# A change to a kernel

A Trainium2 kernel in raw Bass. Each change is traced through the code before it is run; then its result is given, and at the end why.

## The inputs

From the reference program:

~~~python
kernel_name = 'mk_perceiver_d1_seqx_r8_88a35f'
~~~

The reference program's inputs, by name, type and shape:

~~~text
x: float32 [16, 64, 256]
ctx_2048: float32 [16, 128, 256]
itok_BxS_0_1023: int32 [16, 64]
L0_xattn_W_kvc: float32 [256, 64]
L0_xattn_W_dq: float32 [256, 96]
L0_xattn_W_uq: float32 [96, 2048]
L0_xattn_W_qr: float32 [96, 1024]
L0_xattn_W_uk: float32 [64, 2048]
L0_xattn_W_kr: float32 [64, 64]
L0_xattn_W_uv: float32 [64, 2048]
L0_xattn_W_o: float32 [2048, 256]
L0_attn_W_qkv: float32 [768, 256]
L0_attn_b_qkv: float32 [768]
L0_attn_W_out: float32 [256, 256]
L0_attn_b_out: float32 [256]
L0_ffn_router_w: float32 [256, 64]
L0_ffn_router_bias: float32 [64]
L0_ffn_wg: float32 [64, 256, 64]
L0_ffn_wu: float32 [64, 256, 64]
L0_ffn_wd: float32 [64, 64, 256]
L0_ffn_swg: float32 [2, 256, 256]
L0_ffn_swu: float32 [2, 256, 256]
L0_ffn_swd: float32 [2, 256, 256]
~~~

## The kernel

This version passes the check below. Parts that the changes do not touch are left out, as marked.

~~~python
from contextlib import ExitStack
import concourse.bass as bass
from concourse import mybir
ALU = mybir.AluOpType
ACT = mybir.ActivationFunctionType
F32 = mybir.dt.float32
BF16 = mybir.dt.bfloat16
I32 = mybir.dt.int32
U32 = mybir.dt.uint32
AX = mybir.AxisListType
P = 128
NB, LQ, D = 16, 64, 256
LK = 128
N = NB * LQ
NT = N // P
BT = P // LQ
DC = D // P
H, HD = 16, 128
KVC, QC, R = 64, 96, 64
# ... lines 20 to 27 left out
E, F, TOPK = 64, 64, 4
NSH, HS = 2, 256
CAP = P
SLOTS = N * TOPK
NBLK = (SLOTS + E * (CAP - 1)) // CAP
QB = 4
QBUF = 4
NQ = -(-NBLK // (QB * QBUF)) * QBUF
# ... lines 36 to 53 stand in the diff
    with stack:
        def sb(name, shape, dt=F32):
            return stack.enter_context(nc.sbuf_tensor(name, shape, dt))
        def sem(name):
            return stack.enter_context(nc.semaphore(name))
        x_sb = sb("x_sb", [P, NT, D])
# ... lines 60 to 79 left out
        big = sb("big", [P, 8192 + H * HD])
# ... lines 81 to 84 left out
        ident = sb("ident", [P, P])
        ones_f = sb("ones_f", [P, P])
# ... lines 87 to 96 left out
        e_iota = sb("e_iota", [P, E])
        half_neg = sb("half_neg", [P, 1])
        stats = sb("stats", [P, 3, 6])
        held = sb("held", [P, 1])
        mv = sb("mv", [P, 3, 2])
        rstd = sb("rstd", [P, 3, 2])
        rn = sb("rn", [P, D])
# ... lines 104 to 118 left out
        held_p = sb("held_p", [P, NT])
# ... lines 120 to 132 left out
        logit = sb("logit", [P, NT, E])
        biased = sb("biased", [P, E])
# ... lines 135 to 141 stand in the diff
        row_s = sb("row_s", [P, 3, NT])
        silu = sb("silu", [P, 2, 512])
        hid = sb("hid", [P, 2, 512])
        hidT = sb("hidT", [P, 2, 512])
        GW = 512 * DC
        shared = big[:, 0:3 * GW]
# ... lines 148 to 159 stand in the diff
        spare = uqk_flat
# ... lines 161 to 167 stand in the diff
                 ON[:, :, :, :].rearrange("p a b c -> p (a b c)")]
# ... lines 169 to 175 stand in the diff
        def bank(b):
# ... lines 177 to 184 stand in the diff
        got = [sem(f"got{k}") for k in range(GB)]
        ld_x, ld_ctx, ld_w1, ld_w2, ld_small, ld_late, st_out = (sem(n) for n in (
            "ld_x", "ld_ctx", "ld_w1", "ld_w2", "ld_small", "ld_late", "st_out"))
        zeroed, consts, masks, mask_step = (sem(n) for n in ("zeroed", "consts", "masks", "mask_step"))
        su_pe, su_ev = sem("su_pe"), sem("su_ev")
        names = """x_stat x_aggr x_veps x_rstd x_norm x_nT_pe x_nT x_ctxT_pe x_ctxT x_kvT_pe x_kvT
            x_qcT_pe x_qcT x_kr_pe x_krb x_kr x_kvn_pe x_kvn x_q_pe x_q x_qr_pe x_sin0 x_sin1 x_qn0 x_qn1 x_qt_pe0 x_qt_pe1 x_qt_pe2 x_qt_pe3 x_qt0 x_qt1 x_qt2 x_qt3
            x_s0_pe x_s1_pe x_mx0 x_mx1 x_sub0 x_sub1 x_exp0 x_exp1
            x_pl0_pe x_ph0_pe x_pl1_pe x_ph1_pe x_pl0 x_ph0 x_pl1 x_ph1
            x_o0_pe x_o1_pe x_rec0 x_rec1 x_on0 x_on1 x_ot0_pe x_ot1_pe x_ot0 x_ot1 x_y_pe x_res
# ... lines 195 to 201 stand in the diff
        def done(eng, name, t):
            if isinstance(t, int) and t < 0:
                return
            eng.wait_ge(S[name], t + 1)
        ZEROS = NBLK * CAP * D // P // ZW
# ... lines 207 to 221 left out
        SETUP = 8
        block = stack.enter_context(nc.Block())
# ... lines 224 to 230 stand in the diff
                    steps[(kind, what)](tiles[kind])
        def run_tiles(eng, steps):
            interleave(steps, 0, None, None)
            interleave(steps, 1, 0, None)
            with eng.Fori(2, NT) as t:
                interleave(steps, t, t - 1, t - 2)
            interleave(steps, None, NT - 1, NT - 2)
            interleave(steps, None, None, NT - 1)
        def halves(buf):
            return buf[:, 0:GW], buf[:, GW:2 * GW], buf[:, 2 * GW:3 * GW].rearrange("p (n d) -> p n d", d=D)
        def run_quads(eng, step):
# ... lines 242 to 246 left out
            for g in range(NQ - QBUF, NQ):
                step(g, g % QBUF, g // QBUF)
        def shared_hidden(eng, ops, u):
            k = u % 2
# ... lines 251 to 261 stand in the diff
            sp.dma_start(ctx_sb[:, :, :], ctxr[0]).then_inc(ld_ctx, 16)
            sp.dma_start(st_uqT, w_uqT).then_inc(ld_w1, 16)
            sp.dma_start(st_kuvT[:, 0, :, :], w_ukuvT[:, 0, :, :]).then_inc(ld_w1, 16)
            sp.dma_start(w_qr_sb[:, :], w_qr).then_inc(ld_w1, 16)
            sp.dma_start(st_kuvT[:, 1, :, :], w_ukuvT[:, 1, :, :]).then_inc(ld_late, 16)
            sp.dma_start(w_o_sb, w_o.rearrange("(h p) d -> p h d", p=HD)).then_inc(ld_late, 16)
            sp.dma_start(w_qkvT[:, :, :], w_qkv_T).then_inc(ld_late, 16)
            sp.dma_start(w_outT[:, :, :], w_out_T).then_inc(ld_late, 16)
            sp.dma_start(bqk_sb[:, :], b_qk).then_inc(ld_late, 16)
            sp.dma_start(bv_sb[:, :], b_v.rearrange("(o d) -> o d", o=1).to_broadcast([P, D])).then_inc(ld_late, 16)
            sp.dma_start(bout_sb[:, :], b_out.rearrange("(o d) -> o d", o=1).to_broadcast([P, D])).then_inc(ld_late, 16)
# ... lines 273 to 291 stand in the diff
                    done(sp, "q_xT_pe", g - QBUF)
                sp.dma_start(x_blk[k].rearrange("p (j d) -> p j d", j=QB),
                             xs.rearrange("(g j p) d -> g p j d", j=QB, p=P)[g]).then_inc(ld_tok[k], 16)
# ... lines 295 to 316 left out
        def _(pool):
# ... lines 318 to 322 left out
            g.memset(half_neg[:, :], -0.5).then_inc(zeroed, 1)
            g.memset(kv_nat[:, :, KVC:KVC + 1], 1.0).then_inc(consts, 1)
            g.memset(v_nat[:, :, 2 * SD:2 * SD + 1], 1.0).then_inc(consts, 1)
            g.iota(key_iota[:, :], pattern=[[1, LK]], base=0, channel_multiplier=0,
                   allow_small_or_imprecise_dtypes=True).then_inc(consts, 1)
# ... lines 328 to 336 stand in the diff
                            base=0, pattern=[[-1, P]], channel_multiplier=1).then_inc(consts, 1)
            for b in range(BT):
                g.affine_select(out=pick[:, b, :, :], in_=pick[:, b, :, :], compare_op=ALU.not_equal,
                                fill=1.0, base=-LQ * b, pattern=[[0, 2], [-1, LQ]],
                                channel_multiplier=1).then_inc(consts, 1)
            g.affine_select(out=causal[:, :, :], in_=causal[:, :, :], compare_op=ALU.is_ge,
                            fill=NEG, base=0, pattern=[[-LQ, BT], [-1, LQ]],
                            channel_multiplier=1).then_inc(consts, 1)
            g.affine_select(out=head_of[:, :], in_=ones_f[:, 0:P // SD], compare_op=ALU.is_ge,
                            fill=0.0, base=0, pattern=[[-SD, P // SD]],
                            channel_multiplier=1).then_inc(mask_step, 1)
            pool.wait_ge(mask_step, 1)
            g.affine_select(out=head_of[:, :], in_=head_of[:, :], compare_op=ALU.is_ge,
                            fill=0.0, base=SD - 1, pattern=[[SD, P // SD]],
                            channel_multiplier=-1).then_inc(consts, 1)
            def x_rstd(t):
                done(pool, "x_veps", t)
                g.tensor_tensor(rstd[:, 0, 1:2], rstd[:, 0, 0:1], half_neg[:, :], ALU.pow).then_inc(S["x_rstd"], 1)
            def x_qn(t):
# ... lines 356 to 358 left out
            def a_rstd(t):
                done(pool, "a_veps", t)
                g.tensor_tensor(rstd[:, 1, 1:2], rstd[:, 1, 0:1], half_neg[:, :], ALU.pow).then_inc(S["a_rstd"], 1)
            def a_qbd(t):
# ... lines 363 to 371 left out
            def a_resb(t):
# ... lines 373 to 375 left out
                if isinstance(t, int) and t == 0:
                    pool.wait_ge(ld_late, 16 * LATE)
                g.tensor_tensor(x_sb[:, t, :], x_sb[:, t, :], bout_sb[:, :], ALU.add).then_inc(S["a_resb"], 1)
# ... lines 379 to 399 stand in the diff
                               y_blk[k].rearrange("p (j d) -> p j d", j=QB)).then_inc(st_y[k], 16)
            run_quads(pool, store_quad)
            for k in range(QBUF):
                pool.wait_ge(st_y[k], 16 * (NQ // QBUF))
            for n in range(TOPK * NT):
                t, j = divmod(n, TOPK)
# ... lines 406 to 412 stand in the diff
            def turned_key_weights():
                dve.wait_ge(ld_w2, 48)
                v.tensor_scalar(w_kr_rot[:, 0:HALF], w_kr_sb[:, HALF:R], -1.0, None, ALU.mult).then_inc(masks, 1)
# ... lines 416 to 422 stand in the diff
                dist2 = rt_b[:, :, :].rearrange("p h r -> p (h r)").rearrange("p (t k) -> p t k", t=NT)
                v.tensor_tensor(dist, key_iota[:, :].unsqueeze(1).to_broadcast([P, NT, LK]),
                                seg_f[:, :].unsqueeze(2).to_broadcast([P, NT, LK]), ALU.subtract).then_inc(masks, 1)
                dve.wait_ge(masks, 4)
                v.tensor_scalar(dist2, dist, 0.0, NEG, ALU.is_gt, ALU.mult).then_inc(masks, 1)
                v.tensor_scalar(dist, dist, float(-LOOKBACK), NEG, ALU.is_lt, ALU.mult).then_inc(masks, 1)
# ... lines 429 to 431 left out
            def keep(n, formed):
                _, dst, src = formed
                dve.wait_ge(su_pe, n + 1)
                v.tensor_copy(dst, src).then_inc(su_ev, 1)
            def s_uvo(g):
# ... lines 437 to 464 left out
                v.tensor_copy(xnT[:, :, :], bank(1)[:, 0:DC * P].rearrange("p (c n) -> p c n", c=DC)).then_inc(S["x_nT"], 1)
# ... lines 466 to 468 left out
                v.tensor_copy(qcT[:, :], bank(3)[0:QC, 0:P]).then_inc(S["x_qcT"], 1)
# ... lines 470 to 511 left out
            def x_on(t, b):
                banks = ((1, 4), (3, 0))[b]
                done(dve, f"x_o{b}_pe", t)
                for n, k in enumerate(banks):
                    o = bank(k)[:, 0:4 * (KVC + 1)].rearrange("p (h c) -> p h c", h=4)
                    v.reciprocal(x_rec[:, b, 4 * n:4 * n + 4], o[:, :, KVC]).then_inc(S[f"x_rec{b}"], 1)
                dve.wait_ge(S[f"x_rec{b}"], 2 * t + 2)
                done(dve, f"x_ot{b}_pe", t - 1)
                for n, k in enumerate(banks):
                    o = bank(k)[:, 0:4 * (KVC + 1)].rearrange("p (h c) -> p h c", h=4)
                    last = v.tensor_tensor(ON[:, b, 4 * n:4 * n + 4, :], o[:, :, 0:KVC],
                                           x_rec[:, b, 4 * n:4 * n + 4].unsqueeze(2).to_broadcast([P, 4, KVC]), ALU.mult)
                last.then_inc(S[f"x_on{b}"], 1)
# ... lines 525 to 527 left out
                v.tensor_tensor(x_sb[:, t, :], x_sb[:, t, :], bank(4)[:, 0:D], ALU.add).then_inc(S["x_res"], 1)
# ... lines 529 to 535 left out
                v.tensor_copy(anT[:, :, :], bank(5)[:, 0:DC * P].rearrange("p (c n) -> p c n", c=DC)).then_inc(S["a_nT"], 1)
# ... lines 537 to 564 left out
            def a_res(t):
                done(dve, "a_y_pe", t)
                done(dve, "a_resb", t)
                v.tensor_tensor(x_sb[:, t, :], x_sb[:, t, :], bank(6)[:, 0:D], ALU.add).then_inc(S["a_res"], 1)
            def r_norm(t):
                def step(n, ins):
                    ins.then_inc(S["r_pick"], 1)
                    dve.wait_ge(S["r_pick"], PICKS * t + n)
                done(dve, "a_res", t)
                v.memset(held[:, :], 0.0)
                step(1, v.bn_stats(stats[:, 2, :], x_sb[:, t, :]))
                v.memset(held[:, :], 0.0)
                step(2, v.bn_aggr(mv[:, 2, :], stats[:, 2, :]))
# ... lines 578 to 584 stand in the diff
                def step(n, ins):
                    ins.then_inc(S["r_pick"], 1)
                    dve.wait_ge(S["r_pick"], PICKS * t + n)
                done(dve, "r_l_pe", t)
                if isinstance(t, int) and t == 0:
                    dve.wait_ge(ld_r, 32)
                    dve.wait_ge(su_ev, SETUP)
                logits_t = bank(7)[:, D:D + E]
                v.tensor_copy(logit[:, t, :], logits_t).then_inc(S["r_pick"], 1)
                step(6, v.tensor_tensor(biased[:, :], logits_t, rb_sb[:, :], ALU.add))
                v.memset(held[:, :], 0.0)
                step(7, v.max(top_v[:, :], biased[:, :]))
                v.memset(held[:, :], 0.0)
                step(8, v.max_index(top_i[:, :], top_v[:, :], biased[:, :]))
# ... lines 599 to 606 stand in the diff
                ("x", 6): x_kr, ("a", 3): a_v, ("x", 8): x_rope, ("a", 4.5): a_soft,
# ... lines 608 to 614 stand in the diff
                ins.then_inc(route, 1)
# ... lines 616 to 673 stand in the diff
                done(dve, "q_hT_pe", g - 1)
                up = bank(2).rearrange("p (j w f) -> p j w f", j=QB, w=2)[:, :, 1, :]
                v.tensor_tensor(hid_q, sil_q.unsqueeze(2).to_broadcast([P, QB, 2, F]),
                                up.unsqueeze(2).to_broadcast([P, QB, 2, F]), ALU.mult).then_inc(S["q_hid"], 1)
# ... lines 678 to 697 left out
        def _(act):
# ... lines 699 to 706 left out
            def x_ctxT(t):
                done(act, "x_ctxT_pe", t)
                done(act, "x_kvT_pe", t - 1)
                s.copy(ctxT[:, :, :, :], bank(0).rearrange("p (c b k) -> p c b k", c=DC, b=BT)).then_inc(S["x_ctxT"], 1)
            def x_kvT(t):
                done(act, "x_kvT_pe", t)
                done(act, "x_s1_pe", t - 1)
                s.copy(KK[0:KVC, :, :], bank(2)[0:KVC, 0:BT * LK].rearrange("p (b k) -> p b k", b=BT)).then_inc(S["x_kvT"], 1)
            def x_kvn(t):
# ... lines 716 to 722 stand in the diff
                done(act, "x_qt_pe3", t - 1)
                s.copy(QN[:, :, 0:KVC], ps[:, 2:4, :].rearrange("p a (h c) -> p (a h) c", c=KVC)).then_inc(S["x_q"], 1)
            def x_qt(t):
# ... lines 726 to 738 left out
            def x_ot(t, b):
                done(act, f"x_ot{b}_pe", t)
                done(act, "x_y_pe", t - 1)
                s.copy(OT[:, :, :, b, :], bank((1, 2)[b]).rearrange("p (k r q) -> p k r q", k=H // 4, r=2)).then_inc(S[f"x_ot{b}"], 1)
            def a_qk(t):
# ... lines 744 to 763 left out
            def a_ot(t):
                done(act, "a_ot_pe", t)
                done(act, "a_y_pe", t - 1)
                s.copy(aOT[:, :, :, :], bank(5)[:, 0:2 * P].rearrange("p (b r q) -> p r b q", b=BT, r=2)).then_inc(S["a_ot"], 1)
            def r_T(t):
                done(act, "r_T_pe", t)
                done(act, "r_l_pe", t - 1)
# ... lines 771 to 795 stand in the diff
                done(act, "q_up_pe", g - 1)
                s.copy(xT_q.rearrange("p (a n) -> p a n", a=2), ps[:, 0:2, :]).then_inc(S["q_xT"], 1)
            def quad(g, k, i):
                done(act, "q_up_pe", g)
                done(act, "q_hid", g - 1)
                gate = bank(2).rearrange("p (j w f) -> p j w f", j=QB, w=2)[:, :, 0, :]
                s.activation(sil_q, gate, ACT.Silu).then_inc(S["q_silu"], 1)
# ... lines 803 to 805 left out
            run_quads(act, quad)
# ... lines 807 to 813 stand in the diff
                for dst, a, b in formed[0]:
                    last = m.matmul(dst, a, b, start=True, stop=True)
                last.then_inc(su_pe, 1)
            def s_uvo(g):
# ... lines 818 to 823 left out
            def x_ctxT(t):
# ... lines 825 to 830 left out
            def x_nT(t):
# ... lines 832 to 836 left out
            def x_kvT(t):
# ... lines 838 to 888 left out
            def x_s(t, b):
                if b == 0:
                    done(pe, "x_kr", t)
                    if isinstance(t, int) and t == 0:
                        pe.wait_ge(masks, 7)
                for a in range(2):
                    if b == 0:
                        done(pe, f"x_qt{2 * a}", t)
                        done(pe, f"x_qt{2 * a + 1}", t)
                    for h in range(4):
                        p = 4 * a + h
                        m.matmul(bank(2 * b + a)[:, h * LK:(h + 1) * LK],
                                 QT[:, b, 2 * p:2 * p + 2, :], KK[:, b, :], start=(h == 0), stop=False,
                                 skip_group_check=True)
                    last = m.matmul(bank(2 * b + a), pick[:, b, :, :],
                                    neg_mask[:, t, :].unsqueeze(1).to_broadcast([P, 4, LK]),
                                    start=False, stop=True, skip_group_check=True)
                last.then_inc(S[f"x_s{b}_pe"], 1)
            def x_p(t, b):
                done(pe, f"x_exp{b}", t)
                if b == 1:
                    done(pe, "x_ph0", t)
                lo, hi = ((4, 0), (0, 2))[b]
                for name, k, p0 in ((f"x_pl{b}_pe", lo, 0), (f"x_ph{b}_pe", hi, 4)):
                    for h in range(4):
                        last = tr(bank(k)[:, h * P:(h + 1) * P], xp[:, b, p0 + h, :])
                    last.then_inc(S[name], 1)
            def x_o(t, b):
                done(pe, f"x_pl{b}", t)
                done(pe, f"x_ph{b}", t)
                w = KVC + 1
                for n, k in enumerate(((1, 4), (3, 0))[b]):
                    for h in range(4):
                        last = m.matmul(bank(k)[:, h * w:(h + 1) * w], xpT[:, b, 4 * n + h, :], kv_nat[:, b, :],
                                        start=True, stop=True)
                last.then_inc(S[f"x_o{b}_pe"], 1)
            def x_ot(t, b):
                done(pe, f"x_on{b}", t)
                for k in range(H // 4):
                    last = tr(bank((1, 2)[b])[:, k * P:(k + 1) * P], ON[:, b, 2 * k:2 * k + 2, :])
                last.then_inc(S[f"x_ot{b}_pe"], 1)
# ... lines 930 to 953 left out
            def a_v(t):
# ... lines 955 to 959 left out
            def a_s(t):
                pe.wait_ge(S["a_qbd"], 4 * t + 4)
                done(pe, "a_k", t)
                for b in range(BT):
                    for p in range(HPAIR):
                        c, h = divmod(2 * p, P // SD)
                        m.matmul(bank(5 + b)[:, p * LQ:(p + 1) * LQ], qbd[:, b, c, h:h + 2, :],
                                 kT[:, c, b * LQ:(b + 1) * LQ], start=(p == 0), stop=False,
                                 skip_group_check=True)
# ... lines 969 to 972 left out
            def a_p(t):
                done(pe, "a_exp", t)
                done(pe, "a_v", t)
                if not isinstance(t, int) or t > 0:
                    pe.wait_ge(S["r_pick"], PICKS * (t - 1) + 6)
# ... lines 978 to 980 left out
                    last.then_inc(S[name], 1)
# ... lines 982 to 987 stand in the diff
                    for p in range(HPAIR):
# ... lines 989 to 991 left out
            def a_ot(t):
# ... lines 993 to 996 left out
            def a_y(t):
                done(pe, "a_ot", t)
                for par in range(2):
                    last = m.matmul(bank(6)[:, 0:D], aOT[:, par, :, :], w_outT[:, par, :],
                                    start=(par == 0), stop=(par == 1))
                last.then_inc(S["a_y_pe"], 1)
            def r_T(t):
                pe.wait_ge(S["r_pick"], PICKS * t + 4)
                done(pe, "a_v", t + 1) if not (isinstance(t, int) and t == NT - 1) else None
                if isinstance(t, int) and t == 0:
                    pe.wait_ge(ld_r, 32)
                odd_even = rn[:, :].rearrange("p (n c) -> p c n", c=DC)
                for c in range(DC):
                    last = tr(bank(7)[:, c * P:(c + 1) * P], odd_even[:, c, :])
                last.then_inc(S["r_T_pe"], 1)
            def r_l(t):
                pe.wait_ge(S["r_T"], 2 * t + 2)
                for c in range(DC):
# ... lines 1015 to 1047 stand in the diff
                done(pe, "f_hid", u)
                done(pe, "f_hT", u - 1)
# ... lines 1050 to 1078 stand in the diff
            def turn_tokens(g, k, i):
                pe.wait_ge(ld_tok[k], 16 * (i + 1))
# ... lines 1081 to 1137 left out
    ins = np.concatenate([wg.reshape(E, P, DC, F), wu.reshape(E, P, DC, F)], axis=3).reshape(E, P, 2 * DC * F)
    down = wd.reshape(E, F, 2, D // 2).transpose(0, 2, 1, 3).reshape(E, P, D // 2)
# ... lines 1140 to 1143 left out
    turned = lambda w, width: w.reshape(width, H, HD).transpose(2, 1, 0)
# ... lines 1145 to 1176 left out
~~~

## The check

Each version is built for the chip and then run in the instruction-level simulator with its race detector on. The run must end, and the outputs must be finite and agree with the reference within bounds. A version can fail by a data race, a semaphore race, a deadlock, NaN or inf, wrong values, a read of memory that it has not written, or a refusal by the build. The simulator fills memory that was never written with NaN and refuses most reads of bytes that still belong to an earlier tile.

## Change 1, to the kernel above

~~~diff
--- before.py
+++ after.py
@@ -36,18 +36,19 @@
 NBLK = NQ * QB
 WROW = 2 * DC * F + D // 2
 GB = 4
-EID_STEPS = 5 + 2 * (E.bit_length() - 1) + 5
-SUB_STEPS = EID_STEPS + 1 + 2 * TOPK + 2
+SUB_STEPS = 2
 GATE_STEPS = SUB_STEPS + 4 + 2 * TOPK
-RANKS_AT, EID_AT = 1, 3
 LATE = 8
-LEAD = 2
 ORDER = [("x", 1), ("b", 1), ("y", 18), ("b", 2), ("x", 2), ("a", 0), ("x", 3), ("x", 4), ("a", 0.5),
-         ("b", 3), ("x", 5), ("x", 6), ("x", 7), ("a", 1), ("x", 8), ("a", 2), ("s", 0), ("a", 3),
-         ("x", 9), ("s", 1), ("x", 10), ("b", 4), ("s", 2), ("x", 11), ("a", 4), ("x", 12), ("b", 5),
-         ("s", 3), ("a", 4.5), ("x", 12.5), ("x", 14), ("b", 6), ("x", 13), ("a", 4.7), ("a", 5),
-         ("x", 16), ("x", 15), ("a", 6), ("x", 17), ("b", 7)]
-PICKS = 11
+         ("b", 3), ("e", 4), ("x", 5), ("x", 6), ("x", 7), ("a", 1), ("e", 0), ("x", 8), ("a", 2), ("s", 0),
+         ("a", 3), ("x", 9), ("s", 1), ("x", 10), ("b", 4), ("e", 1), ("s", 2), ("x", 11), ("a", 4),
+         ("x", 12), ("b", 5), ("s", 3), ("a", 4.5), ("x", 12.5), ("x", 14), ("b", 6), ("e", 5), ("e", 2),
+         ("x", 13), ("a", 4.7), ("a", 5), ("b", 7), ("x", 16), ("x", 15), ("e", 3), ("b", 8), ("a", 6),
+         ("b", 9), ("x", 17)]
+E_FIRST = 4
+E_LAST = 6
+PICKS = 12
+WAVES = 12
 def build(nc, x, ctx, seg, w_kvc, w_dq, w_uqT, w_qr, w_ukuvT, w_kr, w_o, w_qkv_T, b_qk, b_v,
           w_out_T, b_out, router_w, router_b, w_exp, swg, swu, swd, rope_k, rope_q, out, xs, ys):
     stack = ExitStack()
@@ -135,7 +136,6 @@
         comb = sb("comb", [P, NT, E])
         chosen = sb("chosen", [P, NT, E])
         picked = sb("picked", [P, NT, E])
-        slot_of = sb("slot_of", [P, NT, E])
         top_v = sb("top_v", [P, 8])
         top_i = sb("top_i", [P, 8], U32)
         top_f = sb("top_f", [P, 8])
@@ -148,12 +148,19 @@
         part_iota = sb("part_iota", [P, 1])
         tri = sb("tri", [P, P], BF16)
         ones_b = sb("ones_b", [P, P], BF16)
-        slot_f = sb("slot_f", [P, TOPK, NT])
-        slot_u = sb("slot_u", [P, TOPK, NT], U32)
+        slot_f = sb("slot_f", [P, TOPK])
+        slot_u = sb("slot_u", [P, NT, TOPK], U32)
         gate_j = sb("gate_j", [P, TOPK, NT])
-        cnt_i = sb("cnt_i", [P, 2, E], I32)
-        cnt_f = sb("cnt_f", [P, 3, E])
-        eid_col = sb("eid_col", [P, 1])
+        slot_now = sb("slot_now", [P, TOPK], U32)
+        taken = sb("taken", [P, 3 * E + 2])
+        tokens_of, room_of, last_of = (taken[:, E * n:E * n + E] for n in range(3))
+        blocks_all = taken[:, 3 * E:3 * E + 1]
+        eid_col = taken[:, 3 * E + 1:3 * E + 2]
+        wk = sb("wk", [P, 12, E])
+        sum_1 = sb("sum_1", [P, 1])
+        chosen_now = sb("chosen_now", [P, E], BF16)
+        block_1 = sb("block_1", [P, 1])
+        e_scaled = sb("e_scaled", [P, E])
         eid_i = sb("eid_i", [1, P], I32)
         uqk_flat = w_qkvT[:, :, :].rearrange("p c n -> p (c n)")
         w_blk = big[:, 3 * GW:3 * GW + QBUF * QB * WROW].rearrange("p (k j n) -> p k j n", k=QBUF, j=QB)
@@ -161,7 +168,6 @@
         sil_q = spare[:, 0:QB * F].rearrange("p (j f) -> p j f", j=QB)
         hid_q = spare[:, 256:256 + 2 * QB * F].rearrange("p (j r f) -> p j r f", j=QB, r=2)
         hT_q = spare[:, 768:768 + QB * P]
-        chosen_b = sb("chosen_b", [P, NT, E], BF16)
         ZW = 2048
         zeros = big[:, 3 * GW:3 * GW + ZW]
         x_blk = [QT_flat[:, 1024:2048], xpT_flat[:, 0:1024], xpT_flat[:, 1024:2048],
@@ -169,7 +175,6 @@
         y_blk = [QN_flat[:, 0:1024], QN_flat[:, 1024:2048], QT_flat[:, 0:1024],
                  OT[:, :, :, :, :].rearrange("p a b c d -> p (a b c d)")]
         xT_q = rt_b[:, :, :].rearrange("p h r -> p (h r)")
-        x3 = big[:, 5120:5120 + NT * D].rearrange("p (t d) -> p t d", t=NT)
         is_all = big[:, 7168:7168 + NT * TOPK * E].rearrange("p (t j e) -> p t j e", j=TOPK, t=NT)
         y_got = uvo_sb[:, :, :, :].rearrange("p a b c -> p (a b c)")[:, 0:GB * D].rearrange("p (k d) -> p k d", k=GB)
         ps = stack.enter_context(nc.psum_tensor("ps", [P, 8, 512], F32))
@@ -177,8 +182,8 @@
             return ps[:, b, :]
         ld_r = sem("ld_r")
         ld_shared, zero_done, scattered = (sem(n) for n in ("ld_shared", "zero_done", "scattered"))
-        route, route_ex, rank_pe, eid_pe, slots_ready, eid_ready, chosen_ready = (sem(n) for n in (
-            "route", "route_ex", "rank_pe", "eid_pe", "slots_ready", "eid_ready", "chosen_ready"))
+        route, route_ex, eid_pe, eid_ready = (sem(n) for n in (
+            "route", "route_ex", "eid_pe", "eid_ready"))
         ld_tok = [sem(f"ld_tok{k}") for k in range(QBUF)]
         ld_exp = [sem(f"ld_exp{k}") for k in range(QBUF)]
         st_y = [sem(f"st_y{k}") for k in range(QBUF)]
@@ -195,7 +200,7 @@
             a_stat a_aggr a_veps a_rstd a_norm a_nT_pe a_nT a_qk_pe a_q a_k a_qbd a_v_pe a_v
             a_s_pe a_mx a_sub a_exp a_pl_pe a_ph_pe a_pl a_ph a_o_pe a_rec a_on a_ot_pe a_ot
             a_y_pe a_res a_resb
-            r_pick r_rstd r_keep r_T_pe r_T r_l_pe""".split()
+            r_pick r_slot r_rank_pe r_rstd r_T_pe r_T r_l_pe""".split()
         names += ["f_gu_pe", "f_silu", "f_hid", "f_hT_pe", "f_hT", "f_y_pe", "f_acc", "q_xT_pe", "q_xT",
                   "q_up_pe", "q_silu", "q_hid", "q_hT_pe", "q_hT", "q_down_pe", "q_y", "combined"]
         S = {n: sem(n) for n in names}
@@ -224,7 +229,11 @@
         def interleave(steps, t_x, t_a, t_b):
             tiles = {"x": t_x, "y": t_a, "a": t_a, "b": t_b}
             for kind, what in ORDER:
-                if kind == "s":
+                if kind == "e":
+                    first = t_a is not None
+                    if t_x is None and kind in steps and first == (what < E_FIRST):
+                        steps[kind](what)
+                elif kind == "s":
                     if t_a is None and kind in steps and t_x == 0:
                         steps[kind](what)
                 elif tiles[kind] is not None and (kind, what) in steps:
@@ -251,11 +260,11 @@
             done(eng, "f_silu", u)
             done(eng, "f_hT_pe", u - 2)
             done(eng, "f_hid", u - 1)
-            ops.tensor_tensor(hid[:, k, :], silu[:, k, :], bank(2 + k), ALU.mult).then_inc(S["f_hid"], 1)
+            ops.tensor_tensor(hid[:, k, :], silu[:, k, :], bank(2), ALU.mult).then_inc(S["f_hid"], 1)
         def shared_result(eng, ops, u):
             done(eng, "f_y_pe", u)
             done(eng, "f_acc", u - 1)
-            ops.tensor_tensor(x_sb[:, u, :], x_sb[:, u, :], bank(6)[:, 0:D],
+            ops.tensor_tensor(x_sb[:, u, :], x_sb[:, u, :], bank(3)[:, 0:D],
                               ALU.add).then_inc(S["f_acc"], 1)
         @block.sync
         def _(sp):
@@ -273,19 +282,23 @@
             sp.dma_start(x_sb[:, 1:, :], xr[:, 1:, :]).then_inc(ld_late, 16)
             sp.dma_start(rb_sb[:, :], router_b.rearrange("(o e) -> o e", o=1).to_broadcast([P, E])).then_inc(ld_r, 16)
             sp.dma_start(rw_sb[:, :, :], router_w.rearrange("(p c) e -> p c e", c=DC)).then_inc(ld_r, 16)
-            with sp.Fori(1, NT) as t:
+            def load_ctx(t):
                 done(sp, "x_ctxT_pe", t - 1)
                 sp.dma_start(ctx_sb[:, :, :], ctxr[t]).then_inc(ld_ctx, 16)
-            sp.wait_ge(su_ev, SETUP)
+            load_ctx(1)
+            sp.wait_ge(su_ev, SETUP + 1)
+            xs_flat = xs.rearrange("(p r) d -> p (r d)", p=P)
+            for n in range(ZEROS):
+                sp.dma_start(xs_flat[:, n * ZW:(n + 1) * ZW], zeros).then_inc(zero_done, 16)
+                if n == ZEROS // 2:
+                    load_ctx(2)
             gate, up, down = halves(shared)
             for dst, src in ((gate, swg), (up, swu)):
                 sp.dma_start(dst.rearrange("p (s n) -> p s n", s=NSH),
                              src.rearrange("s (p c) h -> p s (c h)", c=DC)).then_inc(ld_shared, 16)
             sp.dma_start(down, swd.rearrange("s (n p) d -> p (s n) d", p=P)).then_inc(ld_shared, 16)
-            sp.wait_ge(su_ev, SETUP + 1)
-            xs_flat = xs.rearrange("(p r) d -> p (r d)", p=P)
-            for n in range(ZEROS):
-                sp.dma_start(xs_flat[:, n * ZW:(n + 1) * ZW], zeros).then_inc(zero_done, 16)
+            with sp.Fori(3, NT) as t:
+                load_ctx(t)
             picks = [sp.alloc_register(f"expert{j}") for j in range(QB)]
             def load_tokens(g, k):
                 if g_not_first(g):
@@ -328,9 +341,14 @@
             g.iota(e_iota[:, :], pattern=[[1, E]], base=0, channel_multiplier=0,
                    allow_small_or_imprecise_dtypes=True).then_inc(consts, 1)
             g.memset(ones_b[:, :], 1.0).then_inc(zeroed, 1)
+            g.memset(taken[:, :], 0.0).then_inc(consts, 1)
+            g.iota(block_1[:, :], pattern=[[0, 1]], base=CAP, channel_multiplier=CAP,
+                   allow_small_or_imprecise_dtypes=True).then_inc(consts, 1)
             g.iota(part_iota[:, :], pattern=[[0, 1]], base=0, channel_multiplier=1,
                    allow_small_or_imprecise_dtypes=True).then_inc(consts, 1)
             pool.wait_ge(zeroed, 6)
+            pool.wait_ge(consts, 7)
+            g.tensor_scalar(e_scaled[:, :], e_iota[:, :], 1.0 / CAP, None, ALU.mult).then_inc(consts, 1)
             g.affine_select(out=tri[:, :], in_=ones_b[:, :], compare_op=ALU.is_ge, fill=0.0,
                             base=-1, pattern=[[1, P]], channel_multiplier=-1).then_inc(consts, 1)
             g.affine_select(out=ident[:, :], in_=ident[:, :], compare_op=ALU.not_equal, fill=1.0,
@@ -379,21 +397,17 @@
             def r_rstd(t):
                 pool.wait_ge(S["r_pick"], PICKS * t + 3)
                 g.tensor_tensor(rstd[:, 2, 1:2], rstd[:, 2, 0:1], half_neg[:, :], ALU.pow).then_inc(S["r_rstd"], 1)
-            def r_keep(t):
-                pool.wait_ge(S["r_pick"], PICKS * t + 4)
+            def r_scatter(t):
                 if isinstance(t, int) and t == 0:
-                    pool.wait_ge(su_ev, SETUP)
-                g.tensor_copy(x3[:, t, :], rn[:, :]).then_inc(S["r_keep"], 1)
-            run_tiles(pool, {("b", 3): r_rstd, ("b", 5): r_keep, ("x", 1): x_rstd, ("x", 8): x_qn,
-                             ("a", 0): a_rstd, ("a", 2): a_qbd, ("a", 3): a_resb})
-            pool.wait_ge(zero_done, 16 * ZEROS)
-            pool.wait_ge(slots_ready, 1)
-            done(pool, "r_keep", NT - 1)
-            for t in range(NT):
+                    pool.wait_ge(zero_done, 16 * ZEROS)
+                pool.wait_ge(S["r_slot"], WAVES * t + WAVES)
+                g.tensor_tensor(held_p[:, 0:1], half_neg[:, :], half_neg[:, :], ALU.mult)
                 for j in range(TOPK):
                     g.indirect_dma_start(
-                        out=xs, out_offset=bass.IndirectOffsetOnAxis(ap=slot_u[:, j, t:t + 1], axis=0),
-                        in_=x3[:, t, :], in_offset=None).then_inc(scattered, 16)
+                        out=xs, out_offset=bass.IndirectOffsetOnAxis(ap=slot_now[:, j:j + 1], axis=0),
+                        in_=rn[:, :], in_offset=None).then_inc(scattered, 16)
+            run_tiles(pool, {("b", 3): r_rstd, ("b", 9): r_scatter, ("x", 1): x_rstd, ("x", 8): x_qn,
+                             ("a", 0): a_rstd, ("a", 2): a_qbd, ("a", 3): a_resb})
             def store_quad(gq, k, _):
                 done(pool, "q_y", gq)
                 pool.dma_start(ys.rearrange("(g j p) d -> g p j d", j=QB, p=P)[gq],
@@ -406,7 +420,7 @@
                 done(pool, "combined", n - GB)
                 g.indirect_dma_start(
                     out=y_got[:, n % GB, :], out_offset=None, in_=ys,
-                    in_offset=bass.IndirectOffsetOnAxis(ap=slot_u[:, j, t:t + 1], axis=0)).then_inc(got[n % GB], 16)
+                    in_offset=bass.IndirectOffsetOnAxis(ap=slot_u[:, t, j:j + 1], axis=0)).then_inc(got[n % GB], 16)
         @block.vector
         def _(dve):
             v = nc.vector
@@ -416,7 +430,7 @@
                 v.tensor_copy(w_kr_rot[:, HALF:R], w_kr_sb[:, 0:HALF]).then_inc(masks, 1)
             def band_masks():
                 dve.wait_ge(ld_small, 48)
-                dve.wait_ge(consts, 11)
+                dve.wait_ge(consts, 14)
                 v.tensor_copy(seg_f[:, :], seg_i[:, :]).then_inc(masks, 1)
                 dve.wait_ge(masks, 3)
                 dist = xp[:, 0, :, :].rearrange("p h k -> p (h k)").rearrange("p (t k) -> p t k", t=NT)
@@ -578,7 +592,8 @@
                 step(3, v.tensor_scalar(rstd[:, 2, 0:1], mv[:, 2, 1:2], EPS, None, ALU.add))
                 done(dve, "r_rstd", t)
                 done(dve, "r_T_pe", t - 1)
-                done(dve, "r_keep", t - 1)
+                if not isinstance(t, int) or t > 0:
+                    dve.wait_ge(scattered, 16 * TOPK * t)
                 v.tensor_scalar(rn[:, :], x_sb[:, t, :], mv[:, 2, 0:1], rstd[:, 2, 1:2],
                                 ALU.subtract, ALU.mult).then_inc(S["r_pick"], 1)
             def r_choose(t):
@@ -599,8 +614,51 @@
                 step(9, v.tensor_copy(top_f[:, :], top_i[:, :]))
                 step(10, v.tensor_tensor(is_all[:, t, :, :], e_iota[:, :].unsqueeze(1).to_broadcast([P, TOPK, E]),
                                          top_f[:, 0:TOPK].unsqueeze(2).to_broadcast([P, TOPK, E]), ALU.is_equal))
-                v.tensor_reduce(chosen[:, t, :], is_all[:, t, :, :].rearrange("p j e -> p e j"), AX.X,
-                                ALU.add).then_inc(S["r_pick"], 1)
+                step(11, v.tensor_reduce(chosen[:, t, :], is_all[:, t, :, :].rearrange("p j e -> p e j"), AX.X,
+                                         ALU.add))
+                done(dve, "r_rank_pe", t - 1)
+                v.memset(held[:, :], 0.0)
+                v.tensor_copy(chosen_now[:, :], chosen[:, t, :]).then_inc(S["r_pick"], 1)
+            def r_slots(t, part):
+                def wave(n, *ins):
+                    ins[-1].then_inc(S["r_slot"], 1)
+                    dve.wait_ge(S["r_slot"], WAVES * t + n)
+                local, add, cnt, rank, more, flag, ids, diff, over, slot, tmp = (wk[:, n, :] for n in range(11))
+                if part == 0:
+                    done(dve, "r_rank_pe", t)
+                    wave(1, v.tensor_copy(wk[:, 0:2, :], bank(6)[:, 0:2 * E].rearrange("p (a e) -> p a e", a=2)))
+                    wave(2, v.tensor_tensor(cnt, tokens_of, add, ALU.add),
+                         v.tensor_tensor(rank, tokens_of, local, ALU.add))
+                    wave(3, v.tensor_tensor(more, cnt, room_of, ALU.is_gt),
+                         v.tensor_copy(tokens_of, cnt),
+                         v.tensor_tensor(over, rank, room_of, ALU.is_ge),
+                         v.tensor_tensor(slot, rank, last_of, ALU.add))
+                    wave(4, v.tensor_scalar(flag, more, float(CAP), None, ALU.mult),
+                         v.tensor_tensor(slot, slot, room_of, ALU.subtract))
+                    wave(5, v.tensor_tensor(room_of, room_of, flag, ALU.add))
+                    return
+                v.memset(held[:, :], 0.0)
+                wave(6, v.tensor_tensor(tmp, flag, e_scaled[:, :], ALU.mult),
+                     v.tensor_tensor_scan(ids, ones_f[:, 0:E], flag, blocks_all, ALU.mult, ALU.add))
+                wave(7, v.tensor_copy(blocks_all, ids[:, E - 1:E]),
+                     v.tensor_tensor(diff, ids, last_of, ALU.subtract),
+                     v.scalar_tensor_tensor(tmp, ids, block_1[:, 0:1], tmp, ALU.is_equal, ALU.mult))
+                wave(8, v.scalar_tensor_tensor(over, diff, float(-CAP), over, ALU.add, ALU.mult),
+                     v.scalar_tensor_tensor(flag, flag, 1.0 / CAP, diff, ALU.mult, ALU.mult),
+                     v.tensor_reduce(sum_1[:, :], tmp, AX.X, ALU.add))
+                wave(9, v.tensor_tensor(slot, slot, over, ALU.add),
+                     v.tensor_tensor(last_of, last_of, flag, ALU.add),
+                     v.tensor_tensor(eid_col, eid_col, sum_1[:, :], ALU.add))
+                row_slots = picked[:, 0:TOPK, :]
+                wave(10, v.tensor_tensor(row_slots, is_all[:, t, :, :],
+                                         slot.unsqueeze(1).to_broadcast([P, TOPK, E]), ALU.mult))
+                wave(11, v.tensor_reduce(slot_f[:, :], row_slots, AX.X, ALU.add))
+                v.tensor_copy(slot_now[:, :], slot_f[:, :])
+                v.tensor_copy(slot_u[:, t, :], slot_f[:, :]).then_inc(S["r_slot"], 1)
+            def e_beat(u):
+                shared_hidden(dve, v, u)
+                if u >= 2:
+                    shared_result(dve, v, u - 2)
             run_tiles(dve, {
                 "s": s_uvo,
                 ("x", 1): x_norm, ("x", 2): x_nT, ("a", 0): a_stats, ("x", 4): x_qcT, ("a", 0.5): a_norm, ("a", 1): a_nT,
@@ -608,7 +666,8 @@
                 ("x", 10): lambda t: x_soft(t, 0), ("x", 11): lambda t: x_soft(t, 1),
                 ("x", 12): lambda t: x_ph(t, 0), ("x", 14): lambda t: x_ph(t, 1),
                 ("x", 13): lambda t: x_on(t, 0), ("a", 6): a_on,
-                ("x", 15): lambda t: x_on(t, 1), ("b", 2): a_res, ("y", 18): x_res, ("b", 3): r_norm, ("b", 6): r_choose})
+                ("x", 15): lambda t: x_on(t, 1), ("b", 2): a_res, ("y", 18): x_res, ("b", 3): r_norm, ("b", 6): r_choose,
+                ("b", 8): lambda t: r_slots(t, 0), ("b", 9): lambda t: r_slots(t, 1), "e": e_beat})
             steps = [0]
             def link(ins):
                 steps[0] += 1
@@ -616,58 +675,23 @@
                 dve.wait_ge(route, steps[0])
             def over_e(a):
                 return a.unsqueeze(2).to_broadcast([P, NT, E])
-            dve.wait_ge(S["r_pick"], PICKS * NT)
-            v.tensor_copy(chosen_b[:, :, :], chosen[:, :, :]).then_inc(chosen_ready, 1)
-            for u in range(LEAD):
-                shared_hidden(dve, v, u)
-            dve.wait_ge(rank_pe, 1)
-            link(v.tensor_copy(cnt_i[:, 0, :], bank(5)[:, 0:E]))
-            link(v.tensor_scalar(cnt_i[:, 1, :], cnt_i[:, 0, :], CAP - 1, None, ALU.add))
-            link(v.tensor_scalar(cnt_i[:, 0, :], cnt_i[:, 1, :], CAP.bit_length() - 1, None, ALU.logical_shift_right))
-            link(v.tensor_copy(cnt_f[:, 2, :], cnt_i[:, 0, :]))
-            link(v.tensor_copy(cnt_f[:, 0, :], cnt_i[:, 0, :]))
-            src, step = 0, 1
-            while step < E:
-                dst = 1 - src
-                v.tensor_copy(cnt_f[:, dst, 0:step], cnt_f[:, src, 0:step]).then_inc(route, 1)
-                steps[0] += 1
-                link(v.tensor_tensor(cnt_f[:, dst, step:], cnt_f[:, src, step:], cnt_f[:, src, 0:E - step], ALU.add))
-                src, step = dst, 2 * step
-            ends = cnt_f[:, src, :]
-            firsts = cnt_f[:, 1 - src, :]
-            link(v.tensor_tensor(firsts, ends, cnt_f[:, 2, :], ALU.subtract))
-            link(v.tensor_scalar(cnt_f[:, 2, :], ends, part_iota[:, 0:1], None, ALU.is_le))
-            link(v.tensor_reduce(eid_col[:, :], cnt_f[:, 2, :], AX.X, ALU.add))
-            link(v.tensor_scalar(eid_col[:, :], eid_col[:, :], float(E - 1), None, ALU.min))
-            link(v.tensor_scalar(firsts, firsts, float(CAP), None, ALU.mult))
-            assert steps[0] == EID_STEPS, steps
-            link(v.tensor_tensor(slot_of[:, :, :], bank(7).rearrange("p (t e) -> p t e", t=NT),
-                                 firsts.unsqueeze(1).to_broadcast([P, NT, E]), ALU.add))
-            for j in range(TOPK):
-                link(v.tensor_tensor(picked[:, :, :], is_all[:, :, j, :], slot_of[:, :, :], ALU.mult))
-                link(v.tensor_reduce(slot_f[:, j, :], picked[:, :, :], AX.X, ALU.add))
-            v.tensor_copy(slot_u[:, :, :], slot_f[:, :, :]).then_inc(slots_ready, 1)
             dve.wait_ge(eid_pe, 1)
             v.tensor_copy(eid_i[:, :], bank(5)[0:1, 0:P]).then_inc(eid_ready, 1)
-            def shared_tile(u):
-                shared_hidden(dve, v, u)
-                shared_result(dve, v, u - 2)
-            shared_tile(LEAD)
             link(v.tensor_reduce(row_s[:, 0, :], logit[:, :, :], AX.X, ALU.max))
             link(v.tensor_tensor(logit[:, :, :], logit[:, :, :], over_e(row_s[:, 0, :]), ALU.subtract))
             assert steps[0] == SUB_STEPS, steps
-            shared_tile(LEAD + 1)
+            for u in range(E_LAST, NT):
+                e_beat(u)
             dve.wait_ge(route_ex, 1)
             link(v.tensor_tensor(comb[:, :, :], chosen[:, :, :], logit[:, :, :], ALU.mult))
             link(v.tensor_reduce(row_s[:, 1, :], comb[:, :, :], AX.X, ALU.add))
             link(v.reciprocal(row_s[:, 2, :], row_s[:, 1, :]))
             link(v.tensor_tensor(comb[:, :, :], comb[:, :, :], over_e(row_s[:, 2, :]), ALU.mult))
+            shared_result(dve, v, NT - 2)
             for j in range(TOPK):
-                shared_tile(LEAD + 2 + j)
                 link(v.tensor_tensor(picked[:, :, :], is_all[:, :, j, :], comb[:, :, :], ALU.mult))
                 link(v.tensor_reduce(gate_j[:, j, :], picked[:, :, :], AX.X, ALU.add))
-            assert steps[0] == GATE_STEPS and LEAD + 2 + TOPK == NT, steps
-            shared_result(dve, v, NT - 2)
+            assert steps[0] == GATE_STEPS, steps
             shared_result(dve, v, NT - 1)
             def quad(g, k, i):
                 done(dve, "q_silu", g)
@@ -716,7 +740,7 @@
                 done(act, "x_kvn_pe", t)
                 done(act, "x_o1_pe", t - 1)
                 if isinstance(t, int) and t == 0:
-                    act.wait_ge(consts, 11)
+                    act.wait_ge(consts, 14)
                 s.copy(kv_nat[:, :, 0:KVC], bank(1)[:, 0:BT * KVC].rearrange("p (b c) -> p b c", b=BT)).then_inc(S["x_kvn"], 1)
             def x_q(t):
                 done(act, "x_q_pe", t)
@@ -771,25 +795,27 @@
                 src = bank(7)[:, 0:D].rearrange("p (c n) -> p c n", c=DC)
                 s.copy(rnT[:, :, :], src).then_inc(S["r_T"], 1)
                 s.copy(xT[:, :, t, :], src).then_inc(S["r_T"], 1)
+            def turned(u):
+                done(act, "f_hT_pe", u)
+                done(act, "f_y_pe", u - 2)
+                s.copy(hidT[:, u % 2, :], bank(4)).then_inc(S["f_hT"], 1)
+            def e_beat(u):
+                done(act, "f_gu_pe", u)
+                done(act, "f_hid", u - 2)
+                s.activation(silu[:, u % 2, :], bank(u % 2), ACT.Silu).then_inc(S["f_silu"], 1)
+                if u > 0:
+                    turned(u - 1)
             run_tiles(act, {
+                "e": e_beat,
                 ("x", 1): x_ctxT, ("x", 3): x_kvT, ("a", 2): a_qk, ("x", 5): x_kvn, ("x", 7): x_q,
                 ("x", 9): x_qt, ("a", 4.7): a_exp, ("x", 10): lambda t: x_exp(t, 0),
                 ("x", 12.5): lambda t: x_exp(t, 1), ("a", 5): a_pl,
                 ("x", 12): lambda t: x_pl(t, 0), ("x", 14): lambda t: x_pl(t, 1),
                 ("b", 1): a_ot, ("b", 4): r_T, ("x", 16): lambda t: x_ot(t, 0), ("x", 17): lambda t: x_ot(t, 1)})
-            def turned(u):
-                done(act, "f_hT_pe", u)
-                done(act, "f_y_pe", u - 2)
-                s.copy(hidT[:, u % 2, :], bank(4)).then_inc(S["f_hT"], 1)
-            for u in range(NT):
-                done(act, "f_gu_pe", u)
-                done(act, "f_hid", u - 2)
-                s.activation(silu[:, u % 2, :], bank(u % 2), ACT.Silu).then_inc(S["f_silu"], 1)
-                if u > 0:
-                    turned(u - 1)
-                if u == LEAD + 1:
-                    act.wait_ge(route, SUB_STEPS)
-                    s.activation(logit[:, :, :], logit[:, :, :], ACT.Exp).then_inc(route_ex, 1)
+            act.wait_ge(route, SUB_STEPS)
+            s.activation(logit[:, :, :], logit[:, :, :], ACT.Exp).then_inc(route_ex, 1)
+            for u in range(E_LAST, NT):
+                e_beat(u)
             turned(NT - 1)
             def xT_copy(g):
                 done(act, "q_xT_pe", g)
@@ -807,7 +833,7 @@
         @block.tensor
         def _(pe):
             m = nc.tensor
-            pe.wait_ge(consts, 11)
+            pe.wait_ge(consts, 14)
             def tr(dst, src):
                 return m.transpose(dst, src, ident[0:src.shape[0], 0:src.shape[0]])
             def form(formed):
@@ -982,6 +1008,8 @@
             def a_o(t):
                 done(pe, "a_pl", t)
                 done(pe, "a_ph", t)
+                if not isinstance(t, int) or t > 0:
+                    pe.wait_ge(S["r_slot"], WAVES * (t - 1) + 1)
                 w = 2 * SD + 1
                 for b in range(BT):
                     rows = slice(LQ * b, LQ * b + LQ)
@@ -1015,33 +1043,26 @@
                     last = m.matmul(bank(7)[:, D:D + E], rnT[:, c, :], rw_sb[:, c, :],
                                     start=(c == 0), stop=(c == DC - 1))
                 last.then_inc(S["r_l_pe"], 1)
-            run_tiles(pe, {
-                "s": s_uvo,
-                ("x", 1): x_ctxT, ("x", 2): x_nT, ("a", 1): a_nT, ("x", 3): x_kvT, ("x", 4): x_qcT,
-                ("a", 2): a_qk, ("x", 5): x_kvn, ("x", 6): x_kr, ("x", 7): x_q, ("a", 3): a_v,
-                ("x", 8): x_qr, ("a", 4): a_s, ("x", 9): x_qt, ("x", 10): lambda t: x_s(t, 0),
-                ("a", 5): a_p, ("x", 11): lambda t: x_s(t, 1), ("a", 6): a_o,
-                ("x", 12): lambda t: x_p(t, 0), ("b", 1): a_ot, ("x", 13): lambda t: x_o(t, 0),
-                ("b", 2): a_y, ("b", 4): r_T, ("b", 5): r_l, ("x", 14): lambda t: x_p(t, 1), ("x", 15): lambda t: x_o(t, 1),
-                ("x", 16): lambda t: x_ot(t, 0), ("x", 17): lambda t: x_ot(t, 1), ("y", 18): x_y})
-            pe.wait_ge(ld_shared, 48)
             def up_products(u):
                 k = u % 2
+                if u == 0:
+                    pe.wait_ge(ld_shared, 48)
+                    done(pe, "x_res", NT - 1)
+                pe.wait_ge(S["r_T"], 2 * u + 2)
                 done(pe, "f_silu", u - 2)
-                done(pe, "f_hid", u - 2)
+                done(pe, "f_hid", u - 1)
                 gate, up, _ = halves(shared)
-                for w, b in ((gate, k), (up, 2 + k)):
+                for w, b in ((gate, k), (up, 2)):
                     w = w.rearrange("p (s c n) -> p c s n", s=NSH, c=DC)
                     for c in range(DC):
                         last = m.matmul(bank(b), xT[:, c, u, :], w[:, c, :, :], start=(c == 0), stop=(c == DC - 1))
                 last.then_inc(S["f_gu_pe"], 1)
             def down_products(u):
-                k = u % 2
                 done(pe, "f_hT", u)
                 done(pe, "f_acc", u - 1)
                 _, _, down = halves(shared)
                 for n in range(4):
-                    last = m.matmul(bank(6)[:, 0:D], hidT[:, k, n * P:(n + 1) * P], down[:, n, :],
+                    last = m.matmul(bank(3)[:, 0:D], hidT[:, u % 2, n * P:(n + 1) * P], down[:, n, :],
                                     start=(n == 0), stop=(n == 3))
                 last.then_inc(S["f_y_pe"], 1)
             def turn_hidden(u):
@@ -1050,29 +1071,31 @@
                 for n in range(4):
                     last = tr(bank(4)[:, n * P:(n + 1) * P], hid[:, u % 2, n * P:(n + 1) * P])
                 last.then_inc(S["f_hT_pe"], 1)
-            def ranks():
-                pe.wait_ge(chosen_ready, 1)
-                m.matmul(bank(7), tri[:, :], chosen_b[:, :, :], start=True, stop=False, skip_group_check=True)
-                for t in range(NT - 1):
-                    later = NT - 1 - t
-                    m.matmul(bank(7)[:, (t + 1) * E:], ones_b[:, :],
-                             chosen_b[:, t, :].unsqueeze(1).to_broadcast([P, later, E]),
-                             start=False, stop=(t == NT - 2), skip_group_check=True)
-                for t in range(NT):
-                    last = m.matmul(bank(5)[:, 0:E], ones_b[:, :], chosen_b[:, t, :],
-                                    start=(t == 0), stop=(t == NT - 1))
-                last.then_inc(rank_pe, 1)
-            for u in range(NT):
+            def e_beat(u):
                 up_products(u)
-                if u == RANKS_AT:
-                    ranks()
-                if u == EID_AT:
-                    pe.wait_ge(route, EID_STEPS)
-                    m.matmul(bank(5)[0:1, 0:P], eid_col[:, :], ident[:, :], start=True, stop=True).then_inc(eid_pe, 1)
                 if u >= 2:
                     down_products(u - 2)
                 if u >= 1:
                     turn_hidden(u - 1)
+            def r_rank(t):
+                pe.wait_ge(S["r_pick"], PICKS * t + 12)
+                done(pe, "a_res", t)
+                m.matmul(bank(6)[:, 0:E], tri[:, :], chosen_now[:, :], start=True, stop=True)
+                m.matmul(bank(6)[:, E:2 * E], ones_b[:, :], chosen_now[:, :],
+                         start=True, stop=True).then_inc(S["r_rank_pe"], 1)
+            run_tiles(pe, {
+                "s": s_uvo, "e": e_beat, ("b", 7): r_rank,
+                ("x", 1): x_ctxT, ("x", 2): x_nT, ("a", 1): a_nT, ("x", 3): x_kvT, ("x", 4): x_qcT,
+                ("a", 2): a_qk, ("x", 5): x_kvn, ("x", 6): x_kr, ("x", 7): x_q, ("a", 3): a_v,
+                ("x", 8): x_qr, ("a", 4): a_s, ("x", 9): x_qt, ("x", 10): lambda t: x_s(t, 0),
+                ("a", 5): a_p, ("x", 11): lambda t: x_s(t, 1), ("a", 6): a_o,
+                ("x", 12): lambda t: x_p(t, 0), ("b", 1): a_ot, ("x", 13): lambda t: x_o(t, 0),
+                ("b", 2): a_y, ("b", 4): r_T, ("b", 5): r_l, ("x", 14): lambda t: x_p(t, 1), ("x", 15): lambda t: x_o(t, 1),
+                ("x", 16): lambda t: x_ot(t, 0), ("x", 17): lambda t: x_ot(t, 1), ("y", 18): x_y})
+            pe.wait_ge(S["r_slot"], WAVES * NT)
+            m.matmul(bank(5)[0:1, 0:P], eid_col, ident[:, :], start=True, stop=True).then_inc(eid_pe, 1)
+            for u in range(E_LAST, NT):
+                e_beat(u)
             down_products(NT - 2)
             turn_hidden(NT - 1)
             down_products(NT - 1)
~~~

### Trace

1. Hunks in order.
- Constants: `PICKS` 11 to 12, `WAVES = 12`, `SUB_STEPS = 2`, new `ORDER` with "e" entries and ("b", 7) to ("b", 9).
- Buffers: `slot_of`, `cnt_*`, `chosen_b`, `x3` go; `taken`, `wk`, `slot_now`, `chosen_now`, `block_1`, `e_scaled` and `sum_1` come.
- Semaphores: `rank_pe`, `slots_ready`, `chosen_ready`, `r_keep` go; `r_slot`, `r_rank_pe` come.
- `interleave`: an "e" branch. Shared expert banks: up 2, down 3.
- Sync: zero DMAs to `xs` move ahead of the shared weights, with `load_ctx(2)` in their middle.
- Pool: three more `consts`; `r_scatter` inside the tile loop.
- DVE: `r_slots`, `e_beat`; the serial routing is removed.
- ACT: `consts` 14, beats, Exp moved. PE: `r_rank` on bank 6, `a_o` wait, beats, expert ids on bank 5.

2. `consts`. Increments before `pool.wait_ge(consts, 7)`: kv_nat, v_nat, key_iota, e_iota, taken, block_1, part_iota, which makes 7. Then e_scaled 8, tri 9, ident 10, pick 11 and 12, causal 13, head_of 14. All three waits say 14. Closed.

3. `r_pick` per tile: steps 1, 2, 3, the `rn` write 4, the logit copy 5, steps 6 to 11, `chosen_now` 12. `PICKS = 12`, and `r_rank` waits `PICKS * t + 12`. `r_slot`: waves 1 to 11 and the `slot_u` copy make 12. Closed.

4. Slot arithmetic. The `tri` product counts earlier tokens of the tile, the `ones_b` product gives all counts. One tile adds at most 128 = CAP tokens per expert, so one new block per expert is enough. `ids` is the running end of the allotted blocks, seeded by `blocks_all`. For a new block, `diff - CAP` is new base minus the old `last_of`, which is what an overflowing rank must gain; `last_of` then gains `diff`. For the first tile: room 0, rank 0, `over` 1, slot = 0 + ids - CAP, the base of the block. `eid_col` row p gains e where `ids == CAP * (p + 1)` and the expert is flagged. Blocks total sum of ceil(count/128), at most 95, against NBLK 96. Each wave's results are read only after its wait. Closed.

5. Beats. With `t_x` None and a=7, b=6, entries below `E_FIRST` run as 0, 1, 2, 3; with only b=7, entries 4 and 5 run; then 6 and 7 run after. PE beat u does up(u), down(u-2), turn(u-1); DVE hidden(u), result(u-2); ACT silu(u), turned(u-1). Up(u) rewrites bank 2 after `f_hid` u-1. Up(0) waits `x_res` NT-1, which follows every x use of banks 0 to 4 by way of `x_y`. Closed.

6. Does bank 6 clash? `r_rank(t)` waits `a_res` t, and on PE comes after `a_p`, which waited `a_exp` of the next tile, so the scores in bank 6 have been used. DVE reads it in wave 1; `a_o` waits `WAVES * (t - 1) + 1` before going on. The banks of `a_p` and `a_o` lie in left-out lines, so that part cannot be finished. Two `start=True` products on disjoint columns of one bank need no accumulation between them; the Trainium skill's PSUM page says `first_mm` clears bits, not data.

7. Cycle check. DVE reaches ("b", 8) after PE's ("b", 7), and PE's `a_o` comes later in `ORDER`. Pool's ("b", 9) scatter precedes the next tile's `r_norm`, which waits `16 * TOPK * t`. At b=0 that is 0. `rn` and `slot_now` are therefore rewritten only after their scatters completed. No cycle found.

8. Tail counts: two links give `SUB_STEPS`, then 4 + 8 give 14 = `GATE_STEPS`. Results 6 and 7 follow beat 7's result 5. Closed.

9. What orders the zeroing of `xs` before the scatters? Sync issues ZEROS = 96 * 128 * 256 / 128 / 2048 = 12 DMAs, each incrementing `zero_done`. The old Pool code had an unconditional `pool.wait_ge(zero_done, 16 * ZEROS)` ahead of all scatters. The new one is under `if isinstance(t, int) and t == 0:` in `r_scatter(t)`.

10. Which `t` reaches `r_scatter`? It is a "b" step, with `t_b`. `run_tiles` calls `interleave(steps, 0, None, None)` and `interleave(steps, 1, 0, None)`: no b. Then `with eng.Fori(2, NT) as t: interleave(steps, t, t - 1, t - 2)`: b tiles 0 to 5, where `t - 2` is a loop value and no Python int. Then b = 6 and b = 7 as ints. So tile 0 of kind b is never an int 0, and the condition is false at every traced call. The `zero_done` wait is never emitted on Pool.

11. Do the other guards of that form contradict this? `r_T` and `r_choose` guard `ld_r` in the same way, which would also never emit, in code that passes. Those loads are issued on the sync queue before `load_ctx(1)`, whose completion PE presumably awaits in a left-out line, so another ordering may cover them if the detector keeps a queue's order. `su_ev` in `r_choose` is counted by DVE itself. So those guards do not show that the condition can be true.

12. Could something else order zeros before scatter 0? Sync issues zeros 0 to 6, then `load_ctx(2)`, then zeros 7 to 11, then the shared weights, then `load_ctx(3)` after `x_ctxT_pe` 2. Scatter 0 runs in the trip x=2, b=0, after at most ctx tile 2 has been used. Even granting queue order, ctx tile 2 stands only behind zeros 0 to 6. Zeros 7 to 11 are behind nothing that Pool, DVE or PE has waited for: `ld_shared` is first awaited in `up_products(0)`, in the drain, and `r_slot` comes from DVE, which waits on no zero DMA. The Trainium skill's DMA page says that nothing orders DMAs across engines but the completion semaphore.

13. Do the bytes meet? Zero n covers `xs_flat[:, n*2048:(n+1)*2048]` with rows grouped `(p r)`: 8 of every 96 rows of `xs`. Scatter 0 writes 512 rows from block bases 0, 128, 256 and on. Rows 56 to 95 of each group of 96 belong to zeros 7 to 11, and the early blocks reach such rows when an expert has enough tokens. With many experts opened, bases such as 256 = 2 * 96 + 64 lie in zero 8 directly, and 1024 = 10 * 96 + 64 too. So the writes overlap, unordered. If a zero landed late it would also erase a token row.

14. Weighing. Slot arithmetic, counts, beats and semaphores close. The riskiest change does not: the guard on `zero_done` cannot be true for kind b, so the first scatters and the later zero DMAs write the same DRAM with no order between them. That holds on every schedule for a detector that follows ordering; wrong values would be possible but later. The forecast is a data race on `xs`.

Verdict before the run: it fails with a data race (chance of passing: 21 in 100).

### Result

The version failed with a data race.

~~~text
RaceCondition: Single-core race (core 0)
WRITE(expert_tokens) without proper synchronization with prior op WRITE(expert_tokens) that updates zero_done to 144, but this WRITE only waited on zero_done >= 112. Both are SDMA packets (numbered per (queue, engine) ring, over the whole run, in the order their producers registered them): prior is packets on HWDGE queue of SP (qSPDynamicHW) engines 0,1,2,3,4,5,6,7,8,9,10,11,12,13,14,15 (#24 on engine 0); current is packet #0 on SWDGE queue 0 (qPoolDynamic) engine 0: different DMA queues, and nothing but a waited semaphore orders packets across queues. Remedy: wait the earlier DMA's semaphore  [cut]
Prior Instruction I-79 :  SP DMACopy out=[dt.float32@expert_tokens_set+16384:[[24576, 128], [1, 2048]]] in=[dt.float32@big_set+3072:[[10240, 128], [1, 2048]]] queue=qSPDynamicHW mode=Copy oob_is_err=True cce_op=AluOpType.bypass single_packet=False ant_dge_precooked=True  update:S[zero_done]+=16
Current Instruction I-658 :  PL DMACopy out=[dt.float32@expert_tokens_set:[[256, 12288], [1, 256]]] in=[dt.float32@rn_set:[[256, 128], [1, 256]], dt.uint32@slot_now_set:[[4, 128], [1, 1]], R[Pool_last_index_656]] queue=qPoolDynamic mode=Copy oob_is_err=True cce_op=AluOpType.bypass single_packet=False ant_dge_precooked=False  update:S[scattered]+=16
  F
~~~

## Trying a fix

Steps 9, 10 and 12 found this: `zero_done` reaches 144 with a zero DMA behind `load_ctx(2)`, while scatter 0 holds only 112. The Pool wait must be emitted. Dead `t == 0` guards on `ld_r` in `r_choose` and `r_T` are mended too.

~~~diff
--- before.py
+++ after.py
@@ -399,6 +399,5 @@
                 g.tensor_tensor(rstd[:, 2, 1:2], rstd[:, 2, 0:1], half_neg[:, :], ALU.pow).then_inc(S["r_rstd"], 1)
             def r_scatter(t):
-                if isinstance(t, int) and t == 0:
-                    pool.wait_ge(zero_done, 16 * ZEROS)
+                pool.wait_ge(zero_done, 16 * ZEROS)
                 pool.wait_ge(S["r_slot"], WAVES * t + WAVES)
                 g.tensor_tensor(held_p[:, 0:1], half_neg[:, :], half_neg[:, :], ALU.mult)
@@ -602,6 +601,6 @@
                     dve.wait_ge(S["r_pick"], PICKS * t + n)
                 done(dve, "r_l_pe", t)
+                dve.wait_ge(ld_r, 32)
                 if isinstance(t, int) and t == 0:
-                    dve.wait_ge(ld_r, 32)
                     dve.wait_ge(su_ev, SETUP)
                 logits_t = bank(7)[:, D:D + E]
@@ -1032,6 +1031,5 @@
                 pe.wait_ge(S["r_pick"], PICKS * t + 4)
                 done(pe, "a_v", t + 1) if not (isinstance(t, int) and t == NT - 1) else None
-                if isinstance(t, int) and t == 0:
-                    pe.wait_ge(ld_r, 32)
+                pe.wait_ge(ld_r, 32)
                 odd_even = rn[:, :].rearrange("p (n c) -> p c n", c=DC)
                 for c in range(DC):
~~~

Every scatter now waits for all 12 zero DMAs, count 192. Sync issues them after context tile 1 has been used, which needs no scatter, so no cycle arises. Both `ld_r` loads are issued before any tile waits, and repeated waits on a final count are harmless. The remaining risk is a second fault that the first one hid, likely in the routing waves, the drain beats or banks in left-out lines. Chance of passing: 72 in 100.

The patched version passed the check.

The run confirms that the emitted `zero_done` wait cures the race and that no second fault shows in the check; the patched version was not run on a chip. Only zeros 7 to 11 stand behind the use of context tile 1; zeros 0 to 6 are issued once context tile 0 has been used, and neither point needs a scatter. Nothing of the change is given up: zeroing may still overlap the tiles before the first scatter. The two `ld_r` hunks were not tested alone and are not proven necessary. `dve.wait_ge(su_ev, SETUP)` in `r_choose` stands behind the same dead guard, so it is not emitted either.

## Why change 1 failed

The deciding rule is that only a waited semaphore orders DMA packets across queues; the message states it, and so in substance does the Trainium skill's DMA page. Before the change, Pool waited for all the zero DMAs unconditionally, ahead of every scatter. By the DMA page a chip lacks the order too, and a late zero could erase token rows; the failing version was not run on one.

The trace in hindsight. Steps 9, 10 and 12 decided it, and they hold: the unreachable guard, and zeros 7 to 11 left unordered behind `load_ctx(2)`.

Step 6 left the banks of `a_p` and `a_o` open, and step 11 guessed at a left-out PE wait behind `ld_r`. Step 12's credit for tile 2's context also leans on left-out waits, and the message's count agrees with it. The patched version keeps the bank 6 code, so the simulator accepts it. It makes both `ld_r` waits unconditional, so its pass does not settle whether they were needed. It leaves the `su_ev` guard dead, and passes without that wait.

To carry over. When a one-time wait moves into a software-pipelined step behind an `isinstance(t, int) and t == 0` guard, list the values that step's index takes: a stage whose tile 0 is first met inside the hardware loop never emits the wait.
